# A change to a kernel

A Trainium2 kernel in raw Bass. Each change is traced through the code before it is run; then its result is given, and at the end why.

## The inputs

From the reference program:

~~~python
kernel_name = 'mk_gnn_resnorm_d2_gnn_r8_0943e0'
~~~

The reference program's inputs, by name, type and shape:

~~~text
x: float32 [12500, 64]
src: int32 [200000]
dst: int32 [200000]
edge_attr_32: float32 [200000, 32]
L0_gnn_u: float32 [1]
L0_gnn_W1f: float32 [96, 128]
L0_gnn_b1f: float32 [128]
L0_gnn_W2f: float32 [128, 64]
L0_gnn_b2f: float32 [64]
L0_gnn_W1p: float32 [96, 128]
L0_gnn_b1p: float32 [128]
L0_gnn_W2p: float32 [128, 64]
L0_gnn_b2p: float32 [64]
L0_gnn_Wc1: float32 [128, 128]
L0_gnn_bc1: float32 [128]
L0_gnn_Wc2: float32 [128, 64]
L0_gnn_bc2: float32 [64]
L1_gnn_Wl0: float32 [64, 64]
L1_gnn_bl0: float32 [64]
L1_gnn_Wr0: float32 [64, 64]
L1_gnn_Wl1: float32 [64, 64]
L1_gnn_bl1: float32 [64]
L1_gnn_Wr1: float32 [64, 64]
~~~

## The kernel

This version passes the check below. Parts that the changes do not touch are left out, as marked.

~~~python
from contextlib import ExitStack
import concourse.bass as bass
from concourse import mybir
F32 = mybir.dt.float32
I32 = mybir.dt.int32
F16 = mybir.dt.float16
BF16 = mybir.dt.bfloat16
ALU = mybir.AluOpType
ACT = mybir.ActivationFunctionType
AX_X = mybir.AxisListType.X
P = 128
N = 12500
E = 200000
D = 64
# ... lines 15 to 22 left out
W = 64
NW = N + W
BLOCKS = -(-N // P)
NP = BLOCKS * P
SBG = 15
SBS = 14
PEG = SBG * SBS
SPAN = 512
NA = N + SPAN
POOLG = 13
AHEAD = 4
INDEXED = 40
TABLE = PEG + SBS * POOLG
RANKED = PEG // 2
XB = 7
# ... lines 38 to 43 stand in the diff
NB = 3
ROWS = 12800
PARTS = 4
ZCOLS = ROWS * D // P // PARTS
# ... lines 48 to 56 left out
def build(nc, x, src, dst, ea, W1f, b1f, W2f, b2f, W1p, b1p, W2p, b2p, Wc1, bc1, Wc2, bc2,
          Wl0, bl0, Wr0, Wl1, bl1, Wr1, out):
    future = [nc.dram_tensor(f"future{q}", [ROWS, D], F32).ap() for q in range(TILES)]
    xT = nc.dram_tensor("xT", [D, NW], F32).ap()
    x1 = nc.dram_tensor("x1", [NP, D], F32).ap()
# ... lines 62 to 67 stand in the diff
            return ctx.enter_context(nc.sbuf_tensor(name, shape, dt))
        stage = [ExitStack()]
        def tmp(name, shape, dt=F32):
            return stage[0].enter_context(nc.sbuf_tensor(name, shape, dt))
        stage_sems = []
        def tsem(name):
            stage_sems.append(stage[0].enter_context(nc.semaphore(name)))
            return stage_sems[-1]
# ... lines 76 to 87 left out
        def sem(name):
            return ctx.enter_context(nc.semaphore(name))
        bank = [ps(f"bank{i}", [P, 512]) for i in range(8)]
# ... lines 91 to 98 stand in the diff
        ones = sb("ones", [P, D])
        window = sb("window", [P, W])
        window_i = sb("window_i", [P, W], I32)
        dump = sb("dump", [P, 1])
# ... lines 103 to 105 left out
        iota16 = sb("iota16", [P, SPAN], F16)
# ... lines 107 to 123 left out
        src_i = sb("src_i", [P, TABLE + POOLG, TILES], I32)
# ... lines 125 to 127 left out
        base_i = sb("base_i", [1, TABLE], I32)
# ... lines 129 to 132 left out
        keys = sb("keys", [P, PEG, 3, TILES], F16)
        rank16 = sb("rank16", [P, PEG, TILES], F16)
        meta = sb("meta", [P, SBS + 1, 2, BLOCKS], F16)
# ... lines 136 to 141 stand in the diff
        s_iota = sem("s_iota")
        def row(v):
            return v.rearrange("(a n) -> a n", a=1)
        def col1(v):
            return v.rearrange("(n a) -> n a", a=1)
        WEIGHTS = [
            (w1px[0:D, :], W1p[0:D, :]), (w1px[D:D + 1, :], row(b1p)), (w1fx[:, :], W1f[0:D, :]),
            (w1pe[W:W + DE, :], W1p[D:D + DE, :]), (w2f[:, :], W2f), (w2p[:, :], W2p),
            (b2frow[:, :], row(b2f).to_broadcast([P, D])), (b2pcol[:, :], col1(b2p)),
            (wc1[:, :], Wc1), (bc1col[:, :], col1(bc1)), (wc2[:, :], Wc2), (bc2col[:, :], col1(bc2)),
            (wlr[:, 0, 0:D], Wl0), (wlr[:, 0, D:2 * D], Wr0), (wlr[:, 1, 0:D], Wl1), (wlr[:, 1, D:2 * D], Wr1),
            (blrow[:, 0, :], row(bl0).to_broadcast([CP, D])), (blrow[:, 1, :], row(bl1).to_broadcast([CP, D])),
# ... lines 154 to 163 left out
        blk16 = tmp("blk16", [98, 3, GROUP], F16)
        iota_i = tmp("iota_i", [P, SPAN], I32)
# ... lines 166 to 184 left out
        (s_float, s_ext, s_rel, s_turn, s_turned, s_rowt, s_row, s_clear, s_centre, s_wt, s_wtc, s_wc,
         sA_zero, sA_t, sA_T) = [tsem(f"set{i}") for i in range(15)]
        sA_zeroed = sem("sA_zeroed")
        sA_pad = sem("sA_pad")
        s_blki = tsem("s_blki")
        s_blk16 = tsem("s_blk16")
        s_blkst = tsem("s_blkst")
        s_off = tsem("s_off")
        s_offb = tsem("s_offb")
        s_key = tsem("s_key")
        s_pad = sem("s_pad")
        s_idx = [tsem(f"s_idx{i}") for i in range(2)]
        sA_x = [tsem(f"sA_x{i}") for i in range(XPARTS)]
        sA_xT = [tsem(f"sA_xT{i}") for i in range(XPARTS)]
        with nc.Block() as block:
# ... lines 200 to 216 left out
            def _(pool):
                nc.gpsimd.memset(ident[:, :], 0.0).then_inc(s_iota, 1)
# ... lines 219 to 223 left out
                nc.gpsimd.iota(dump_i[:, :], pattern=[[0, 1]], base=N, channel_multiplier=1).then_inc(s_iota, 1)
                nc.gpsimd.iota(iota_i[:, :], pattern=[[1, SPAN]], base=1, channel_multiplier=0).then_inc(s_iota, 1)
# ... lines 226 to 234 left out
                nc.gpsimd.tensor_copy(dump[:, :], dump_i[:, :]).then_inc(s_const, 1)
                nc.gpsimd.tensor_copy(iota16[:, :], iota_i[:, :])
                def clear_table(q):
                    part = future[q].rearrange("(h p r) d -> h p (r d)", h=PARTS, p=P)
                    for h in range(PARTS):
                        pool.dma_start(part[h].rearrange("p (k n) -> p k n", k=ZREP),
                                       zero[:, :].unsqueeze(1).to_broadcast([P, ZREP, ZCOLS // ZREP])).then_inc(sA_zeroed, 16)
                pool.wait_ge(sA_zero, 1)
                pool.dma_start(xT[:, N:NW], zero[0:D, 0:W]).then_inc(sA_pad, 16)
                pool.dma_start(x1[N:NP, :], zero[0:NP - N, 0:D]).then_inc(sA_pad, 16)
                pool.dma_start(h1[N:NP, :], zero[0:NP - N, 0:D]).then_inc(sA_pad, 16)
# ... lines 246 to 257 left out
                pool.memset(cnt[:, N:NW], 0.0).then_inc(s_clear, 1)
                pool.wait_ge(sA_pad, 48)
            @block.scalar
            def _(act):
# ... lines 262 to 270 left out
                for c in range(CHUNKS):
                    act.wait_ge(sA_t, c + 1)
                    act.copy(natural(xT_all[:, c * CH:(c + 1) * CH]), slots(bank[c % 2][0:D, 0:CH])).then_inc(sA_T, 1)
            @block.tensor
            def _(pe):
# ... lines 276 to 309 left out
                pe.matmul(bank[4][:, 0:PEG], triu[0:1, :], off[:, :], start=True, stop=True).then_inc(s_offb, 1)
# ... lines 311 to 314 left out
                pe.transpose(bank[6][0:D, 2 * H:3 * H], wc2[:, :], ident[:, :]).then_inc(s_wt, 1)
# ... lines 316 to 318 left out
                pe.matmul(bank[7][0:1, D:2 * D], bc2col[:, :], centre[:, :], start=True, stop=True).then_inc(s_wc, 1)
            @block.vector
            def _(dve):
# ... lines 322 to 344 left out
                dve.tensor_tensor(centre[:, :], ident[0:D, 0:D], mean[:, :], ALU.subtract).then_inc(s_centre, 1)
# ... lines 346 to 349 left out
                for c, size in enumerate(LOADS):
                    for to in (rel, src_i):
                        dve.wait_ge(s_turn, k + 1)
                        t = bank[2 + k % 2][:, 0:TILES * size].rearrange("p (q g) -> p q g", q=TILES)
# ... lines 354 to 357 left out
                dve.memset(src_i[:, GROUPS:TABLE + POOLG, :], 0)
                dve.memset(rel[:, GROUPS:TABLE, :], -1.0e6)
                dve.memset(meta[:, :, :, :], 0.0)
                dve.memset(one16[:, :], 1.0)
                dve.memset(keep[:, :], 1.0).then_inc(s_key, 1)
# ... lines 363 to 368 stand in the diff
                dve.tensor_copy(base0[:, 0:GROUPS], bank[4][0:1, 0:GROUPS]).then_inc(s_turned, 1)
                dve.tensor_copy(spans[:, :], bank[5][0:1, 0:GROUPS]).then_inc(s_row, 1)
                dve.wait_ge(s_row, 1)
# ... lines 372 to 377 left out
                dve.tensor_scalar(rounds_i[:, :], more_i[:, :], 1, None, ALU.add).then_inc(s_row, 1)
                dve.wait_ge(s_turned, 10)
                dve.tensor_copy(base[:, :], base0[:, :])
                first = base0[:, 0:PEG].rearrange("a (s g) -> a s g", s=SBS)
                dve.tensor_tensor(off[:, :].rearrange("a (s g) -> a s g", s=SBS), first,
                                  first[:, :, 0:1].to_broadcast([1, SBS, SBG]), ALU.subtract).then_inc(s_off, 1)
# ... lines 384 to 386 left out
                dve.tensor_scalar(keys[:, :, 1, :], part_k[:, :, :], 1, None, ALU.add)
                dve.wait_ge(s_offb, 1)
                dve.tensor_tensor(drel[:, :, :], rel[:, 0:PEG, :], bank[4][:, 0:PEG].unsqueeze(2).to_broadcast([P, PEG, TILES]),
                                  ALU.add).then_inc(s_key, 1)
                dve.wait_ge(s_key, 4)
                dve.tensor_scalar(bad[:, :, :], drel[:, :, :], float(SPAN), 200.0, ALU.is_ge, ALU.mult).then_inc(s_key, 1)
                dve.tensor_scalar(keys[:, :, 2, :], drel[:, :, :], 1.0, 600.0, ALU.add, ALU.min)
                dve.wait_ge(s_key, 5)
                dve.scalar_tensor_tensor(out=keys[:, :, 0, :], in0=bad[:, :, :], scalar=1.0, in1=part_i[:, :, :],
                                         op0=ALU.add, op1=ALU.add)
                dve.wait_ge(s_wt, 1)
                dve.tensor_copy(wc2T[:, :], bank[6][0:D, 2 * H:3 * H]).then_inc(s_wtc, 1)
                turned = bank[6][0:D, 0:4 * D].rearrange("p (l a d) -> p l a d", l=2, a=2)
# ... lines 400 to 402 left out
                dve.tensor_copy(wc2c[:, :], bank[7][:, 0:D])
                dve.tensor_copy(xc[D:D + 1, :], bank[7][0:1, D:2 * D])
# ... lines 405 to 512 left out
        def windows(dve, done):
            dve.tensor_scalar(base_i[:, :], base[:, :], float(N), None, ALU.min).then_inc(done, 1)
# ... lines 515 to 520 left out
        with nc.Fori(0, rounds) as r:
            with nc.Block() as block:
                @block.sync
                def _(sp):
# ... lines 525 to 528 left out
                    def step(g, pair, b, early, ranked):
                        if ranked(0):
# ... lines 531 to 533 left out
                            sp.dma_start(blkb[:, b, :], row_g.to_broadcast([BLOCKS, GROUP])).then_inc(s_blk[b], 16)
# ... lines 535 to 537 left out
                        at = sp.value_load(base_i[0:1, g:g + 1] if isinstance(g, int)
# ... lines 539 to 542 left out
                        sp.dma_start(xwin[:, b, :], xT[:, bass.DynSlice(at, W)]).then_inc(s_win[b], 16)
                    over_groups(sp, step)
                @block.gpsimd
                def _(pool):
                    def gathers(b):
                        for q in range(TILES):
                            pool.indirect_dma_start(
                                out=gbuf[:, b, q, :], out_offset=None, in_=x[:, :],
                                in_offset=bass.IndirectOffsetOnAxis(ap=gidx[:, b, q:q + 1], axis=0)).then_inc(s_gat[b], 16)
                    def scatters(g, b):
# ... lines 553 to 560 left out
                        for q in range(TILES):
                            pool.indirect_dma_start(
                                out=future[q][:, :],
                                out_offset=bass.IndirectOffsetOnAxis(ap=sidx[:, b, q:q + 1], axis=0),
                                in_=sbuf[:, b, q, :], in_offset=None, compute_op=ALU.add).then_inc(s_sc[q], 16)
# ... lines 566 to 583 left out
                def _(dve):
# ... lines 585 to 588 left out
                    dve.memset(meta[:, :, :, :], 0.0).then_inc(s_meta, 1)
# ... lines 590 to 596 left out
                    dve.tensor_scalar(srcm[:, :, :], src_i[:, 0:GROUPS, :], dump[:, 0:1], None, ALU.subtract).then_inc(s_prep, 1)
# ... lines 598 to 600 left out
                    dve.tensor_scalar(srcm[:, :, :], srcm[:, :, :], dump[:, 0:1], None, ALU.add).then_inc(s_prep, 1)
# ... lines 602 to 604 left out
                    def add_sums(g):
                        at = dve.value_load(base_i[0:1, g:g + 1] if isinstance(g, int)
# ... lines 607 to 611 left out
                        dve.tensor_tensor(v, v, psS[:, 0:W], ALU.add).then_inc(s_acc, 1)
                        v = cnt[:, bass.DynSlice(at, W)]
                        dve.tensor_tensor(v, v, psS[0:D, W:2 * W], ALU.add).then_inc(s_acc, 1)
                    def messages(g, b):
                        dve.wait_ge(s_M, g + 1)
                        dve.tensor_tensor(msg[:, b, :, :], psM[:, 0:TILES * D].rearrange("p (q d) -> p q d", q=TILES),
                                          b2frow[:, :].unsqueeze(1).to_broadcast([P, TILES, D]),
                                          ALU.add).then_inc(s_msb, 1)
                        dve.wait_ge(s_away, g + 1)
                        dve.wait_ge(s_eu, 4 * g + 4)
                        dve.scalar_tensor_tensor(out=pick[:, b, :], in0=later[:, b, :], scalar=1.0, in1=away[:, b, :],
                                                 op0=ALU.is_equal, op1=ALU.mult).then_inc(s_pick, 1)
# ... lines 624 to 626 left out
                        dve.tensor_scalar(sidx[:, b, :], pick[:, b, :], dump[:, 0:1], None, ALU.add).then_inc(s_sidx, 1)
                    def front(g, b):
                        dve.tensor_copy(skey[:, b, :], col(srcm, g)).then_inc(s_sm, 1)
                        dve.tensor_tensor(comb[:, b, :, 0:W], window_b,
                                          col(rel, g).unsqueeze(2).to_broadcast([P, TILES, W]),
                                          ALU.is_equal).then_inc(s_oh, 1)
                        dve.wait_ge(s_sm, g + 1)
                        dve.tensor_scalar(away[:, b, :], skey[:, b, :], dump[:, 0:1], None, ALU.subtract).then_inc(s_away, 1)
                    front(0, 0)
                    def count_members(k, pair, b):
# ... lines 637 to 639 left out
                        dve.tensor_scalar(member[:, :], blkb[:, b, :], lane[0:BLOCKS, :], None, ALU.is_equal).then_inc(s_member, 1)
                        if not (isinstance(k, int) and k == 0):
                            dve.tensor_tensor(carry[:, :], count[:, GROUP - 1:GROUP],
                                              keep[0:BLOCKS, k:k + 1] if isinstance(k, int)
                                              else keep[0:BLOCKS, bass.DynSlice(k, 1)], ALU.mult).then_inc(s_carry, 1)
                            dve.wait_ge(s_carry, k)
                        dve.wait_ge(s_member, k + 1)
                        dve.tensor_tensor_scan(count[:, :], member[:, :], member[:, :], carry[:, :],
                                               ALU.add, ALU.max).then_inc(s_count, 1)
# ... lines 649 to 654 left out
                    def places(k):
                        at = slice(k, k + 1) if isinstance(k, int) else bass.DynSlice(k, 1)
# ... lines 657 to 660 left out
                        dve.tensor_copy(keyf[:, :, :], keys[:, at, :, :].rearrange("p a c q -> p (a c) q")).then_inc(s_keyf, 1)
# ... lines 662 to 665 left out
                        for q in range(TILES):
                            dve.tensor_scalar(place[:, q, :], iota16[:, 0:P], rk[:, q:q + 1], None,
                                              ALU.is_equal).then_inc(s_place, 1)
                        dve.wait_ge(s_keyf, k + 1)
                        for q in range(TILES):
                            for c in range(2):
                                dve.tensor_scalar(value[:, q, c, :], iota16[:, 0:BLOCKS], keyf[:, 0, q:q + 1],
                                                  keyf[:, c + 1, q:q + 1], ALU.is_equal, ALU.mult).then_inc(s_place, 1)
                    meta_v = meta[:, :, :, :].rearrange("p s c b -> p (s c b)")
                    def keep_places(k):
                        at = dve.value_load(sbcol[0:1, k:k + 1] if isinstance(k, int)
# ... lines 677 to 680 left out
                        dve.tensor_tensor(v, v, psK, ALU.add).then_inc(s_meta, 1)
# ... lines 682 to 715 left out
                def _(act):
                    def summed(g, b):
# ... lines 718 to 720 left out
                        act.copy(sbuf[:, b, :, :], psD[:, 0:TILES * D].rearrange("p (q d) -> p q d", q=TILES)).then_inc(s_sb, 1)
                    def step(g, pair, b, early, ranked):
# ... lines 723 to 725 left out
                        act.copy(featT[0:W + DE, b, :], psT[0:W + DE, :]).then_inc(s_stk, 1)
                        act.wait_ge(s_W, g + 1)
                        act.copy(wwin[0:W, b, :], psW).then_inc(s_wwin, 1)
                        act.wait_ge(s_X, g + 1)
                        act.copy(srcT[0:D, b, :], psX[0:D, :]).then_inc(s_srcT, 1)
# ... lines 731 to 743 left out
                def _(pe):
                    def sums(g, b, ranked):
                        if not (isinstance(g, int) and g == 0):
                            pe.wait_ge(s_acc, 2 * g)
                        if ranked(2):
                            pe.wait_ge(s_rk, g)
                        if ranked(1):
                            pe.wait_ge(s_own, g + 1)
                            v = own[:, b, :].rearrange("k (p q) -> k q p", q=TILES)
                            for q in range(TILES):
                                last = pe.matmul(psRk[:, q:q + 1], v[:, q, :], one16[0:BLOCKS, :], start=True, stop=True)
                            last.then_inc(s_RK, 1)
                        pe.wait_ge(s_hp, g + 1)
                        for q in range(TILES):
                            pe.matmul(psS[:, 0:W], hidp[:, b, q * P:(q + 1) * P], comb[:, b, q, 0:W],
                                      start=(q == 0), stop=(q == TILES - 1))
                        for q in range(TILES):
                            last = pe.matmul(psS[0:D, W:2 * W], ones[:, :], comb[:, b, q, 0:W],
                                             start=(q == 0), stop=(q == TILES - 1))
                        last.then_inc(s_S, 1)
# ... lines 764 to 843 left out
                    sums(GROUPS - 1, 0, lambda back: False)
# ... lines 845 to 854 left out
        x1_c = x1[0:N, :].rearrange("(c p q) d -> c p (q d)", p=CP, q=CQ)
        h1_c = h1[0:N, :].rearrange("(c p q) d -> c p (q d)", p=CP, q=CQ)
        out_c = out.rearrange("(c p q) d -> c p (q d)", p=CP, q=CQ)
        future_c = [f[0:N, :].rearrange("(c p q) d -> c p (q d)", p=CP, q=CQ) for f in future]
# ... lines 859 to 867 left out
        def per_node(t):
            return t.unsqueeze(2).to_broadcast([CP, CQ, D])
        fut = tmp("fut", [CP, NB, TILES, CQ * D])
        fsum, past, flow, hidc, xT_b, yc, sq, var, rows, spread_b = buffers(
            "c", ("fsum", CP, CQ * D), ("past", D, CH), ("flow", 2 * D, CH), ("hidc", H, CH), ("xTb", D + 1, CH),
            ("yc", CP, CQ * D), ("sq", CP, CQ * D), ("var", CP, CQ), ("rows", CP, CQ * D), ("spread", D, CH))
        ranked = tmp("ranked", [P, PEG, TILES])
# ... lines 875 to 881 stand in the diff
        c_xT = [tsem(f"c_xT{b}") for b in range(NB)]
        c_st = [tsem(f"c_st{b}") for b in range(NB)]
        c_inv_st = [tsem(f"c_inv_st{b}") for b in range(NB)]
        psP, psFu, psH, psO, psTr, psC = bank[0:6]
        psI = bank[6:8]
        with nc.Block() as block:
# ... lines 888 to 908 left out
            def _(pool):
                def sum_tables(c):
# ... lines 911 to 914 left out
                    pool.tensor_tensor(fsum[:, b, :], fut[:, b, 0, :], fut[:, b, 1, :], ALU.add).then_inc(c_s1, 1)
                    pool.wait_ge(c_s1, c + 1)
                    pool.tensor_tensor(fsum[:, b, :], fsum[:, b, :], fut[:, b, 2, :], ALU.add).then_inc(c_s2, 1)
                    pool.wait_ge(c_s2, c + 1)
                    pool.tensor_tensor(fsum[:, b, :], fsum[:, b, :], fut[:, b, 3, :], ALU.add).then_inc(c_sum, 1)
# ... lines 920 to 925 left out
            def _(dve):
                dve.memset(xT_b[D:D + 1, :, :], 1.0).then_inc(c_ones, 1)
                dve.tensor_single_scalar(ranked[:, :, :], rank16[:, :, :], float(P), ALU.is_le).then_inc(c_left, 1)
# ... lines 929 to 931 left out
                dve.tensor_scalar(rel[:, 0:PEG, :], rel[:, 0:PEG, :], float(W), None, ALU.add).then_inc(c_left, 1)
                dve.wait_ge(c_left, 3)
                dve.scalar_tensor_tensor(out=rel[:, 0:PEG, :], in0=placed[:, :, :], scalar=-1.0e6, in1=rel[:, 0:PEG, :],
                                         op0=ALU.mult, op1=ALU.add).then_inc(c_left, 1)
                dve.wait_ge(c_left, 4)
                dve.tensor_reduce(most[:, :], rel[:, :, :].rearrange("p g q -> p (g q)"), AX_X, ALU.max).then_inc(c_left, 1)
                def leftover():
# ... lines 939 to 941 left out
                    dve.tensor_single_scalar(mostrow[:, 1:2], mostrow[:, 0:1], float(W), ALU.is_ge).then_inc(c_left, 1)
                    dve.tensor_scalar(mostrow[:, 2:3], rounds_i[:, :], -1.0, None, ALU.add).then_inc(c_left, 1)
# ... lines 944 to 948 left out
                def past_side(c):
# ... lines 950 to 953 left out
                    dve.scalar_tensor_tensor(out=past[:, b, :], in0=chunk(cnt, c), scalar=b2pcol[:, 0:1],
                                             in1=psP[0:D, 0:CH], op0=ALU.mult, op1=ALU.add).then_inc(c_past, 1)
# ... lines 956 to 972 left out
                def variance(c):
# ... lines 974 to 977 left out
                    dve.tensor_reduce(var[:, b, :], by_slot(sq[:, b, :]), AX_X, ALU.add).then_inc(c_var, 1)
# ... lines 979 to 986 left out
                    dve.tensor_tensor(by_slot(rows[:, b, :]), by_slot(yc[:, b, :]), per_node(var[:, b, :]),
                                      ALU.mult).then_inc(c_rows, 1)
                stages(None, past_side, past_mean, leaky, None, variance, normal)
# ... lines 990 to 995 stand in the diff
                    act.wait_ge(c_F, c + 1)
                    act.copy(natural(flow[D:2 * D, c % NB, :]), slots(psFu[0:D, 0:CH])).then_inc(c_fT, 1)
                def hidden(c):
# ... lines 999 to 1002 left out
                def centred(c):
# ... lines 1004 to 1009 left out
                    act.copy(yc[:, b, :], psO[0:CP, 0:CQ * D]).then_inc(c_yc, 1)
# ... lines 1011 to 1014 left out
                def turned(c):
                    act.wait_ge(c_T, c + 1)
                    act.copy(natural(chunk(acc[D:2 * D, :], c)), slots(psTr[0:D, 0:CH])).then_inc(c_x1T, 1)
                def keep_inverse(c):
# ... lines 1019 to 1022 left out
                    if c >= NB:
                        act.wait_ge(*stored(c_inv_st, c))
                    act.copy(natural(spread_b[:, c % NB, :]), slots(psI[c % 2][0:D, 0:CH])).then_inc(c_spread, 1)
                def spread(c):
# ... lines 1027 to 1035 stand in the diff
                    pe.matmul(psP[0:D, 0:CH], w2p[:, :], chunk(acc, c), start=True, stop=True).then_inc(c_P, 1)
                    if c >= 1:
                        pe.wait_ge(c_max, c)
                    v = natural(chunk(cnt[0:1, :], c))
                    for q in range(CQ):
                        last = pe.transpose(psC[0:CP, q:q + 1], v[:, q, :], ident[0:1, 0:1])
                    last.then_inc(c_C, 1)
                def spread_inverse(c):
# ... lines 1044 to 1046 left out
                    for q in range(CQ):
                        last = pe.transpose(psI[c % 2][0:D, q * CP:(q + 1) * CP], inv[:, c, q:q + 1].to_broadcast([CP, D]),
                                            ident[0:CP, 0:CP])
# ... lines 1050 to 1053 left out
                    for q in range(CQ):
                        last = pe.transpose(psFu[0:D, q * CP:(q + 1) * CP], fsum[:, c % NB, q * D:(q + 1) * D],
                                            ident[0:CP, 0:CP])
# ... lines 1057 to 1074 left out
                def turn_back(c):
# ... lines 1076 to 1078 left out
                    for q in range(CQ):
                        last = pe.transpose(psTr[0:D, q * CP:(q + 1) * CP], rows[:, c % NB, q * D:(q + 1) * D],
                                            ident[0:CP, 0:CP])
# ... lines 1082 to 1084 left out
                pe.wait_ge(c_yc, CHUNKS)
                pe.transpose(psO[0:1, 0:P], most[:, 0:1], ident[:, :]).then_inc(c_mostT, 1)
        next_stage()
        passes = nc.values_load(passes_i[0:1, 0:1], min_val=1, max_val=N // W + 1)
        length = nc.values_load(length_i[0:1, 0:1], min_val=1, max_val=GROUPS)
        ONE_SLOT = [0, 1, 2, 3] * 3 + [2]
        SUM_SLOT = [0, 1, 2] * 4 + [1]
        TAKE = [15 * m // 2 + 5 for m in range(POOLG)]
        def before(slots_, m):
            same = [k for k in range(POOLG) if slots_[k] == slots_[m]]
            at = same.index(m)
            return same[at - 1] - (POOLG if at == 0 else 0)
        ADDS = POOLG + 3
        for layer in range(2):
            oneh = tmp(f"oneh{layer}", [P, 4, TILES, W])
# ... lines 1100 to 1109 stand in the diff
            edge_sems.clear()
            def lsem(name):
                return esem(L + name)
            t_gat = [sem(f"{L}gat{m}") for m in range(POOLG)]
            t_ggat = [sem(f"{L}ggat{q}") for q in range(TILES)]
            t_prep = lsem("prep")
            t_nidx = lsem("nidx")
            t_open = lsem("open")
            t_open2 = lsem("open2")
            t_one = lsem("one")
            t_S = lsem("S")
            t_acc = lsem("acc")
            t_xf = [lsem(f"xf{b}") for b in range(3)]
            t_hi = lsem("hi")
            t_rest = lsem("rest")
            t_mid = lsem("mid")
            t_x = lsem("x")
            t_metaf = lsem("metaf")
# ... lines 1128 to 1148 stand in the diff
                        for m in range(POOLG):
                            if m == 0:
                                pool.wait_ge(t_nidx, i + 1)
                            pool.wait_ge(t_S, POOLG * i + (m + 1))
                            for q in range(TILES):
                                pool.wait_ge(t_at, BLOCKS * i + max((TILES * m + q) * BLOCKS // (TILES * POOLG) - AHEAD, 0) + 1)
                                pool.sem_inc(t_open, 1)
                                pool.indirect_dma_start(
                                    out=gb1[:, m, q, :], out_offset=None, in_=frm[:, :],
                                    in_offset=bass.IndirectOffsetOnAxis(ap=nidx[:, i % 2, m, q:q + 1], axis=0)).then_inc(t_gat[m], 16)
                @block.vector
                def _(dve):
                    def indices(i):
                        dve.tensor_copy(nidx[:, i % 2, :, :], src_i[:, POOLG * i + PEG:POOLG * i + PEG + POOLG, :]).then_inc(t_nidx, 1)
                    dve.sem_inc(t_acc, ADDS)
                    indices(0)
                    dve.tensor_copy(window[:, :], window_i[:, :]).then_inc(t_prep, 1)
                    dve.tensor_copy(base[:, :], base0[:, :]).then_inc(t_prep, 1)
# ... lines 1167 to 1173 stand in the diff
                        dve.tensor_tensor(xf[:, c % 3, :, :], xf[:, c % 3, :, :], pieces[:, own_b, 0:D],
                                          ALU.subtract).then_inc(t_rest, 1)
                        dve.wait_ge(t_mid, c + 1)
# ... lines 1177 to 1191 stand in the diff
                        dve.tensor_tensor(oneh[:, ONE_SLOT[m], :, :], window_b,
                                          rel[:, POOLG * i + PEG + m, :].unsqueeze(2).to_broadcast([P, TILES, W]),
                                          ALU.is_equal).then_inc(t_one, 1)
                    def add_window(at, ps_v, width, i, n):
                        dve.wait_ge(t_acc, ADDS * i + (n + ADDS))
                        v = acc[0:D, bass.DynSlice(at, width)]
                        dve.tensor_tensor(v, v, ps_v, ALU.add).then_inc(t_acc, 1)
# ... lines 1199 to 1232 stand in the diff
                    for c in range(BLOCKS // XB):
                        own_b = slice(c * XB, (c + 1) * XB)
                        act.wait_ge(t_xf[c % 3], 16 * (c // 3 + 1))
# ... lines 1236 to 1267 stand in the diff
                        k = before(SUM_SLOT, m)
                        pe.wait_ge(t_acc, ADDS * i + ((k + 1 + ADDS) if k >= 0 else (k + POOLG + 1)))
# ... lines 1270 to 1288 stand in the diff
                    @block.gpsimd
                    def _(pool):
                        with pool.Fori(0, length) as g:
                            pool.wait_ge(t_nidx, g + 1)
                            pool.sem_inc(t_open, 1)
                            for q in range(TILES):
                                pool.indirect_dma_start(
                                    out=gb1[:, 0, q, :], out_offset=None, in_=frm[:, :],
                                    in_offset=bass.IndirectOffsetOnAxis(ap=nidx[:, 0, 0, q:q + 1], axis=0)).then_inc(t_ggat[q], 16)
                    @block.vector
                    def _(dve):
                        dve.sem_inc(t_acc, 1)
                        dve.tensor_scalar(window[:, :], window[:, :], float(W), None, ALU.add).then_inc(t_prep, 1)
                        dve.tensor_scalar(base[:, :], base[:, :], float(W), None, ALU.add).then_inc(t_prep, 1)
                        dve.wait_ge(t_prep, 2)
                        dve.tensor_scalar(base_i[:, :], base[:, :], float(N), None, ALU.min).then_inc(t_prep, 1)
                        dve.wait_ge(t_prep, 3)
                        with dve.Fori(0, length) as g:
                            dve.tensor_copy(nidx[:, 0, 0, :], src_i[:, bass.DynSlice(g, 1), :].rearrange(
                                "p a q -> p (a q)")).then_inc(t_nidx, 1)
                            dve.tensor_tensor(oneh[:, 0, :, :], window_b,
                                              rel[:, bass.DynSlice(g, 1), :].rearrange(
                                                  "p a q -> p (a q)").unsqueeze(2).to_broadcast([P, TILES, W]),
                                              ALU.is_equal).then_inc(t_one, 1)
                            at = dve.value_load(base_i[0:1, bass.DynSlice(g, 1)], min_val=0, max_val=N)
# ... lines 1314 to 1320 stand in the diff
                            pe.wait_ge(t_one, g + 1)
                            pe.wait_ge(t_acc, g + 1)
                            for q in range(TILES):
# ... lines 1324 to 1330 stand in the diff
            next_stage()
            h_b, hsq, norm, rows = buffers(
                L, ("h", CP, CQ * D), ("hsq", CP, CQ * D), ("norm", CP, CQ), ("rows", CP, CQ * D))
            if layer == 1:
# ... lines 1335 to 1337 left out
            (u_scaled, u_A, u_h, u_hsq, u_n, u_max, u_inv, u_rows, u_T, u_hT, u_y, u_tot, u_mean, u_yc,
             u_ysq, u_sd, u_rs, u_last) = [tsem(f"{L}u{i}") for i in range(18)]
            u_res = [tsem(f"{L}res{b}") for b in range(NB)]
            u_st = [tsem(f"{L}st{b}") for b in range(NB)]
            u_inv_ld = [tsem(f"{L}inv{b}") for b in range(NB)]
            inv_b, = buffers(L + "i", ("inv", D, CH))
            psA = bank[0:2]
            psTr = bank[2:4]
            with nc.Block() as block:
                @block.sync
                def _(sp):
# ... lines 1349 to 1362 left out
                    if layer == 0:
# ... lines 1364 to 1379 left out
                if layer == 1:
                    @block.gpsimd
                    def _(pool):
# ... lines 1383 to 1386 left out
                        def residual(c):
# ... lines 1388 to 1392 left out
                            pool.tensor_tensor(y[:, b, :], rows[:, b, :], res[:, b, :], ALU.add).then_inc(u_y, 1)
# ... lines 1394 to 1403 left out
                def _(dve):
                    def combine(c):
# ... lines 1406 to 1409 left out
                        dve.tensor_tensor(by_slot(h_b[:, b, :]), by_slot(psA[c % 2][0:CP, 0:CQ * D]),
                                          blrow[:, layer, :].unsqueeze(1).to_broadcast([CP, CQ, D]),
                                          ALU.add).then_inc(u_h, 1)
# ... lines 1413 to 1426 left out
                    def mean_y(c):
# ... lines 1428 to 1431 left out
                        dve.tensor_reduce(tot[:, b, :], by_slot(y[:, b, :]), AX_X, ALU.add).then_inc(u_tot, 1)
# ... lines 1433 to 1449 left out
                def _(act):
# ... lines 1451 to 1460 left out
                    def turned(c):
                        act.wait_ge(u_T, c + 1)
                        act.copy(natural(chunk(acc[D:2 * D, :], c)), slots(psTr[c % 2][0:D, 0:CH])).then_inc(u_hT, 1)
# ... lines 1464 to 1522 left out
~~~

## The check

Each version is built for the chip and then run in the instruction-level simulator with its race detector on. The run must end, and the outputs must be finite and agree with the reference within bounds. A version can fail by a data race, a semaphore race, a deadlock, NaN or inf, wrong values, a read of memory that it has not written, or a refusal by the build. The simulator fills memory that was never written with NaN and refuses most reads of bytes that still belong to an earlier tile. The race detector takes semaphore waits and drains, with what follows from them, as order. Queue order serves between TensorE's matmuls and transposes, except in the row-tile case below; on another engine it does not order a compute instruction's write after an earlier compute instruction's read, whatever the distance. It also counts as data races, when nothing orders them, two engines on one PSUM bank and 32-partition quadrant, reads included; two matmuls from different row tiles of one tiling mode into one bank and quadrant; and two Pool instructions in which different Q7 cores both read or both write the same 16 partitions, the cores being counted from each operand's start partition. A wait on an engine's compute instruction covers its earlier compute instructions. Most reads of SBUF or PSUM bytes last written under another tensor's name are refused, padding included.

## Change 1, to the kernel above

~~~diff
--- before.py
+++ after.py
@@ -38,6 +38,12 @@
 XPCS = 3
 RING = 7
 AR = 3
+LEAD = 8
+DR = 14
+PW = XPCS * 64
+STEPS = SBS * BLOCKS
+CHUNKED = STEPS // RING
+MID = 4
 CH = 500
 CP, CQ = 125, 4
 CHUNKS = N // CH
@@ -62,6 +68,7 @@
     h1 = nc.dram_tensor("h1", [NP, D], F32).ap()
     invT = nc.dram_tensor("invT", [D, N], F32).ap()
     blkrow = nc.dram_tensor("blkrow", [PEG, GROUP], F16).ap()
+    lanes = nc.dram_tensor("lanes", [SBS, BLOCKS, P], F16).ap()
     ctx = ExitStack()
     with ctx:
         def sb(name, shape, dt=F32):
@@ -91,8 +98,8 @@
         acc = sb("acc", [P, NA])
         wide = sb("wide", [P, NW])
         cnt = wide[0:D, :]
-        parts16 = wide[:, 0:(BLOCKS * XPCS + 1) * D // 2].bitcast(BF16)
-        pieces = parts16[:, 0:BLOCKS * XPCS * D].rearrange("p (b k) -> p b k", b=BLOCKS)
+        parts16 = wide[:, 0:BLOCKS * XPCS * D // 2].bitcast(BF16)
+        pieces = parts16.rearrange("p (b k) -> p b k", b=BLOCKS)
         ident = sb("ident", [P, P])
         mean = sb("mean", [D, D])
         triu = sb("triu", [P, P])
@@ -136,6 +143,8 @@
         sbcol = sb("sbcol", [1, PEG], I32)
         keep = sb("keep", [P, PEG])
         lane = sb("lane", [P, 1])
+        lane1 = sb("lane1", [P, 1])
+        ident16 = sb("ident16", [P, P], F16)
         one16 = sb("one16", [P, 1], F16)
         s_const = sem("s_const")
         s_weights = sem("s_weights")
@@ -363,6 +372,8 @@
                 dve.wait_ge(s_key, 1)
                 dve.memset(keep[:, :].rearrange("p (s g) -> p s g", s=SBS)[:, :, 0:1], 0.0)
                 dve.tensor_scalar(lane[:, :], dump[:, :], -float(N), None, ALU.add)
+                dve.tensor_scalar(lane1[:, :], dump[:, :], 1.0 - float(N), None, ALU.add)
+                dve.tensor_copy(ident16[:, :], ident[:, :])
                 dve.memset(rel[0:OVERLAP // TILES, GROUPS - 1, :], -1.0e6).then_inc(s_turned, 1)
                 dve.wait_ge(s_rowt, 1)
                 dve.memset(base0[:, GROUPS:TABLE], 0.0)
@@ -875,7 +886,9 @@
         placed = tmp("placed", [P, PEG, TILES])
         most = tmp("most", [P, 1])
         mostrow = tmp("mostrow", [1, 4])
+        lane16 = tmp("lane16", [BLOCKS, SBS, P], F16)
         (c_left, c_mostT) = [tsem(f"c_left{i}") for i in range(2)]
+        (c_turned, c_lane, c_lane_st) = [tsem(f"c_lane{i}") for i in range(3)]
         (c_ones, c_s1, c_s2, c_sum, c_P, c_C, c_past, c_max, c_inv, c_I, c_flow, c_F, c_fT, c_H, c_hb, c_hc, c_O, c_yc,
          c_sq, c_var, c_sd, c_rs, c_rows, c_T, c_x1T, c_spread) = [tsem(f"c_{i}") for i in range(26)]
         c_fut = [tsem(f"c_fut{b}") for b in range(NB)]
@@ -990,6 +1003,13 @@
                 leftover()
             @block.scalar
             def _(act):
+                act.wait_ge(c_turned, 1)
+                for k in range(4):
+                    n = min(4, SBS - 4 * k)
+                    act.copy(lane16[:, 4 * k:4 * k + n, :],
+                             bank[1 + k][0:BLOCKS, 0:n * P].rearrange("b (s p) -> b s p", s=n)).then_inc(c_lane, 1)
+                act.wait_ge(c_lane, 4)
+                act.dma_start(lanes.rearrange("s b p -> b s p"), lane16[:, :, :]).then_inc(c_lane_st, 16)
                 def future_side(c):
                     if c >= NB:
                         act.wait_ge(c_H, c - NB + 1)
@@ -1027,9 +1047,15 @@
                     hidden(c)
                     keep_inverse(c)
                 stages(None, None, future_side, spread, centred, deviation, None, turned)
+                act.wait_ge(c_lane_st, 16)
             @block.tensor
             def _(pe):
+                for i in range(SBS):
+                    last = pe.matmul(bank[1 + i // 4][0:BLOCKS, (i % 4) * P:(i % 4 + 1) * P], meta[:, i, 0, :],
+                                     ident16[:, :], start=True, stop=True)
+                last.then_inc(c_turned, 1)
                 pe.wait_ge(c_ones, 1)
+                pe.wait_ge(c_lane, 4)
                 def past_side(c):
                     if c >= 1:
                         pe.wait_ge(c_past, c)
@@ -1100,10 +1126,11 @@
             gb1 = tmp(f"gb{layer}", [P, POOLG, TILES, D])
             nidx = tmp(f"nidx{layer}", [P, 2, POOLG, TILES], I32)
             xf = tmp(f"xf{layer}", [P, 3, XB, D])
+            laneb = tmp(f"laneb{layer}", [P, 3, RING, P], F16)
             at_src = tmp(f"at_src{layer}", [P, 2, RING, P], BF16)
-            at_dst = tmp(f"at_dst{layer}", [P, RING, SPAN], BF16)
-            dense = tmp(f"dense{layer}", [P, AR, SPAN], BF16)
-            metaf = tmp(f"metaf{layer}", [P, 2, BLOCKS])
+            at_dst = tmp(f"at_dst{layer}", [P, DR, SPAN], BF16)
+            rows16 = tmp(f"rows16{layer}", [P, AR, 2, 4 * D], BF16)
+            metaf = tmp(f"metaf{layer}", [P, BLOCKS])
             midsum = tmp(f"midsum{layer}", [D, SPAN])
             frm = (x1, h1)[layer]
             L = f"L{layer}_"
@@ -1128,21 +1155,35 @@
             t_at = lsem("at")
             t_A = lsem("A")
             t_cp = lsem("cp")
-            t_end = lsem("end")
+            t_pad = lsem("pad")
+            t_src = lsem("src")
+            t_ln = [lsem(f"ln{b}") for b in range(3)]
             t_ap = lsem("ap")
             t_ms = lsem("ms")
             psA = bank[0:AR]
-            psHM = bank[3]
-            psL = bank[4]
-            psG = bank[5:8]
+            psHM = bank[3:5]
+            psL = bank[5:7]
+            def psG(slot):
+                return bank[7][0:D, slot * W:(slot + 1) * W]
             blocks_of = frm.rearrange("(b p) d -> p b d", p=P)
+            def lane_rows(k):
+                row_k = lanes[k // (BLOCKS // RING), (k % (BLOCKS // RING)) * RING:(k % (BLOCKS // RING) + 1) * RING, :]
+                return row_k.rearrange("b p -> (b p)").rearrange("(a n) -> a n", a=1).to_broadcast([P, RING * P])
             with nc.Block() as block:
                 @block.sync
                 def _(sp):
+                    def load_lanes(k):
+                        if k >= 3:
+                            sp.wait_ge(t_src, k - 2)
+                        sp.dma_start(laneb[:, k % 3, :, :].rearrange("p r n -> p (r n)"), lane_rows(k)).then_inc(t_ln[k % 3], 16)
                     for c in range(BLOCKS // XB):
                         if c >= 3:
                             sp.wait_ge(t_x, c - 2)
                         sp.dma_start(xf[:, c % 3, :, :], blocks_of[:, c * XB:(c + 1) * XB, :]).then_inc(t_xf[c % 3], 16)
+                        if c < 3:
+                            load_lanes(c)
+                    for k in range(3, CHUNKED):
+                        load_lanes(k)
                 @block.gpsimd
                 def _(pool):
                     for i in range(SBS):
@@ -1167,7 +1208,7 @@
                     dve.tensor_scalar(base_i[:, :], base0[:, :], float(N), None, ALU.min).then_inc(t_prep, 1)
                     dve.wait_ge(t_prep, 3)
                     dve.tensor_scalar(base[:, 0:PEG], base0[:, 0:PEG], -float(W), None, ALU.add)
-                    dve.memset(parts16[:, BLOCKS * XPCS * D:(BLOCKS * XPCS + 1) * D], 0.0).then_inc(t_end, 1)
+                    dve.memset(rows16[:, :, :, PW:4 * D], 0.0).then_inc(t_pad, 1)
                     for c in range(BLOCKS // XB):
                         own_b = slice(c * XB, (c + 1) * XB)
                         dve.wait_ge(t_hi, c + 1)
@@ -1177,15 +1218,21 @@
                         dve.tensor_tensor(pieces[:, own_b, 2 * D:3 * D], xf[:, c % 3, :, :], pieces[:, own_b, D:2 * D],
                                           ALU.subtract).then_inc(t_x, 1)
                     def sources(k):
-                        dve.tensor_tensor(at_src[:, k % 2, :, :], iota16[:, 0:P].unsqueeze(1).to_broadcast([P, RING, P]),
-                                          metaf[:, 0, k * RING:(k + 1) * RING].unsqueeze(2).to_broadcast([P, RING, P]),
-                                          ALU.is_equal)
-                    def destinations(b):
-                        dve.tensor_scalar(at_dst[:, b % RING, :], iota16[:, :], metaf[:, 1, b:b + 1], None,
+                        dve.wait_ge(t_ln[k % 3], 16 * (k // 3 + 1))
+                        if k >= 2:
+                            dve.wait_ge(t_A, RING * (k - 1))
+                        dve.tensor_scalar(at_src[:, k % 2, :, :], laneb[:, k % 3, :, :], lane1[:, 0:1], None,
+                                          ALU.is_equal).then_inc(t_src, 1)
+                    def destinations(t):
+                        if t >= DR:
+                            dve.wait_ge(t_ap, t - DR + 1)
+                        b = t % BLOCKS
+                        dve.tensor_scalar(at_dst[:, t % DR, :], iota16[:, :], metaf[:, b:b + 1], None,
                                           ALU.is_equal).then_inc(t_at, 1)
                     def places_of(i):
-                        dve.tensor_copy(metaf[:, :, :], meta[:, i, :, :] if isinstance(i, int) else
-                                        meta[:, bass.DynSlice(i, 1), :, :].rearrange("p a c b -> p (a c) b")).then_inc(t_metaf, 1)
+                        if i >= 1:
+                            dve.wait_ge(t_at, BLOCKS * i)
+                        dve.tensor_copy(metaf[:, :], meta[:, i, 1, :]).then_inc(t_metaf, 1)
                         dve.wait_ge(t_metaf, i + 1)
                     def compare(i, m):
                         dve.wait_ge(t_S, POOLG * i + (before(ONE_SLOT, m) + 1 + POOLG))
@@ -1199,34 +1246,38 @@
                     def add_sums(i, m):
                         at = dve.value_load(base_i[0:1, POOLG * i + PEG + m:POOLG * i + PEG + m + 1], min_val=0, max_val=N)
                         dve.wait_ge(t_S, POOLG * i + (m + 1 + POOLG))
-                        add_window(at, psG[SUM_SLOT[m]][0:D, 0:W], W, i, m)
+                        add_window(at, psG(SUM_SLOT[m]), W, i, m)
+                    def add_dense(i):
+                        at = dve.value_load(base_i[0:1, SBG * i:SBG * i + 1], min_val=0, max_val=N)
+                        dve.wait_ge(t_ap, BLOCKS * i + BLOCKS)
+                        add_window(at, psL[i % 2][0:D, :], SPAN, i, POOLG)
+                        add_window(at, psHM[i % 2][0:D, :], SPAN, i, POOLG + 1)
+                        dve.wait_ge(t_ms, i + 2)
+                        add_window(at, midsum[:, :], SPAN, i, POOLG + 2)
                     places_of(0)
                     sources(0)
-                    for b in range(RING):
-                        destinations(b)
+                    for t in range(LEAD):
+                        destinations(t)
                     for i in range(SBS):
                         for b in range(BLOCKS):
+                            t = BLOCKS * i + b
                             for m in range(POOLG):
                                 if b == TAKE[m] - 5:
                                     compare(i, m)
-                            dve.wait_ge(t_A, BLOCKS * i + (b + 1))
-                            if b == BLOCKS - RING:
-                                dve.wait_ge(t_at, BLOCKS * i + BLOCKS)
+                            if t % RING == 0 and t // RING + 1 < CHUNKED:
+                                sources(t // RING + 1)
+                            if b + LEAD == BLOCKS and i + 1 < SBS:
                                 places_of(i + 1)
-                            if b % RING == 0:
-                                sources((b // RING + 1) % (BLOCKS // RING))
-                            destinations((b + RING) % BLOCKS)
+                            if t + LEAD < STEPS:
+                                destinations(t + LEAD)
+                            if b == MID and i >= 1:
+                                add_dense(i - 1)
                             for m in range(POOLG):
                                 if b == TAKE[m] + 2:
                                     add_sums(i, m)
                             if b == INDEXED and i < SBS - 1:
                                 indices(i + 1)
-                        at = dve.value_load(base_i[0:1, SBG * i:SBG * i + 1], min_val=0, max_val=N)
-                        dve.wait_ge(t_ap, BLOCKS * i + BLOCKS)
-                        add_window(at, psL[0:D, :], SPAN, i, POOLG)
-                        add_window(at, psHM[0:D, :], SPAN, i, POOLG + 1)
-                        dve.wait_ge(t_ms, i + 2)
-                        add_window(at, midsum[:, :], SPAN, i, POOLG + 2)
+                    add_dense(SBS - 1)
                 @block.scalar
                 def _(act):
                     act.sem_inc(t_ms, 1)
@@ -1236,32 +1287,45 @@
                         act.copy(pieces[:, own_b, 0:D], xf[:, c % 3, :, :]).then_inc(t_hi, 1)
                         act.wait_ge(t_rest, c + 1)
                         act.copy(pieces[:, own_b, D:2 * D], xf[:, c % 3, :, :]).then_inc(t_mid, 1)
-                    for i in range(SBS):
-                        for b in range(BLOCKS):
-                            act.wait_ge(t_A, BLOCKS * i + (b + 1))
-                            act.copy(dense[:, b % AR, :], psA[b % AR][:, :]).then_inc(t_cp, 1)
+                    def middle(i):
                         act.wait_ge(t_acc, ADDS * i + ADDS)
                         act.wait_ge(t_ap, BLOCKS * i + BLOCKS)
-                        act.copy(midsum[:, :], psHM[D:2 * D, :]).then_inc(t_ms, 1)
+                        act.copy(midsum[:, :], psHM[i % 2][D:2 * D, :]).then_inc(t_ms, 1)
+                    for j in range(STEPS // 2):
+                        act.wait_ge(t_A, 2 * j + 2)
+                        act.copy(rows16[:, j % AR, :, 0:PW],
+                                 psA[j % AR][:, 0:2 * PW].rearrange("p (h k) -> p h k", h=2)).then_inc(t_cp, 1)
+                        if j % (BLOCKS // 2) == 2 and j > 2:
+                            middle(j // (BLOCKS // 2) - 1)
+                    middle(SBS - 1)
                 @block.tensor
                 def _(pe):
                     pe.sem_inc(t_S, POOLG)
-                    def adjacency(i, b):
-                        pe.wait_ge(t_at, BLOCKS * i + (b + 1))
-                        pe.matmul(psA[b % AR][:, :], at_src[:, (b // RING) % 2, b % RING, :], at_dst[:, b % RING, :],
-                                  start=True, stop=True).then_inc(t_A, 1)
-                    def apply(i, b):
-                        pe.wait_ge(t_cp, BLOCKS * i + (b + 1))
-                        if b == 0:
-                            pe.wait_ge(t_acc, ADDS * i + (ADDS - 1))
-                            pe.wait_ge(t_ms, i + 1)
-                        if b == 0:
-                            pe.wait_ge(t_x, 1)
-                            pe.wait_ge(t_end, 1)
-                        if b % XB == XB - 1 and b < BLOCKS - 1:
-                            pe.wait_ge(t_x, b // XB + 2)
-                        pe.matmul(psHM[:, :], pieces[:, b, 0:2 * D], dense[:, b % AR, :], start=(b == 0), stop=(b == BLOCKS - 1))
-                        pe.matmul(psL[:, :], parts16[:, (b * XPCS + 2) * D:(b * XPCS + 4) * D], dense[:, b % AR, :],
+                    def rows_of(t):
+                        b = t % BLOCKS
+                        j = t // 2
+                        if t % RING == 0:
+                            pe.wait_ge(t_src, t // RING + 1)
+                        if t < BLOCKS and b % XB == 0:
+                            pe.wait_ge(t_x, b // XB + 1)
+                        if t % 2 == 0 and j >= AR:
+                            pe.wait_ge(t_cp, j - AR + 1)
+                        pe.matmul(psA[j % AR][:, (t % 2) * PW:(t % 2 + 1) * PW], at_src[:, (t // RING) % 2, t % RING, :],
+                                  pieces[:, b, :], start=True, stop=True).then_inc(t_A, 1)
+                    def apply(t):
+                        i, b = t // BLOCKS, t % BLOCKS
+                        j = t // 2
+                        if t % 2 == 0:
+                            pe.wait_ge(t_cp, j + 1)
+                        if t == 0:
+                            pe.wait_ge(t_pad, 1)
+                        pe.wait_ge(t_at, t + 1)
+                        if b == 0 and i >= 2:
+                            pe.wait_ge(t_acc, ADDS * (i - 1) + ADDS - 1)
+                            pe.wait_ge(t_ms, i)
+                        pe.matmul(psHM[i % 2][:, :], rows16[:, j % AR, t % 2, 0:2 * D], at_dst[:, t % DR, :],
+                                  start=(b == 0), stop=(b == BLOCKS - 1))
+                        pe.matmul(psL[i % 2][:, :], rows16[:, j % AR, t % 2, 2 * D:4 * D], at_dst[:, t % DR, :],
                                   start=(b == 0), stop=(b == BLOCKS - 1)).then_inc(t_ap, 1)
                     def sums(i, m):
                         pe.wait_ge(t_one, POOLG * i + (m + 1))
@@ -1270,19 +1334,19 @@
                         pe.wait_ge(t_gat[m], 64 * i + 64)
                         pe.sem_inc(t_open2, 1)
                         for q in range(TILES):
-                            last = pe.matmul(psG[SUM_SLOT[m]][0:D, 0:W], gb1[:, m, q, :], oneh[:, ONE_SLOT[m], q, :],
+                            last = pe.matmul(psG(SUM_SLOT[m]), gb1[:, m, q, :], oneh[:, ONE_SLOT[m], q, :],
                                              start=(q == 0), stop=(q == TILES - 1))
                         last.then_inc(t_S, 1)
-                    for i in range(SBS):
-                        for b in range(BLOCKS):
-                            adjacency(i, b)
-                            if b >= 2:
-                                apply(i, b - 2)
-                            for m in range(POOLG):
-                                if b == TAKE[m]:
-                                    sums(i, m)
-                        apply(i, BLOCKS - 2)
-                        apply(i, BLOCKS - 1)
+                    for j in range(STEPS // 2 + 1):
+                        if j < STEPS // 2:
+                            rows_of(2 * j)
+                            rows_of(2 * j + 1)
+                        if j >= 1:
+                            for t in (2 * j - 2, 2 * j - 1):
+                                apply(t)
+                                for m in range(POOLG):
+                                    if t % BLOCKS == TAKE[m]:
+                                        sums(t // BLOCKS, m)
             clear(edge_sems)
             with nc.Fori(0, passes) as r:
                 with nc.Block() as block:
@@ -1314,7 +1378,7 @@
                             dve.wait_ge(t_acc, g + 1)
                             dve.wait_ge(t_S, g + 1)
                             v = acc[0:D, bass.DynSlice(at, W)]
-                            dve.tensor_tensor(v, v, psG[0][0:D, 0:W], ALU.add).then_inc(t_acc, 1)
+                            dve.tensor_tensor(v, v, psG(0), ALU.add).then_inc(t_acc, 1)
                     @block.tensor
                     def _(pe):
                         with pe.Fori(0, length) as g:
@@ -1324,7 +1388,7 @@
                                 pe.wait_ge(t_ggat[q], r * (16 * GROUPS) + (16 * g + 16))
                             pe.sem_inc(t_open, 1)
                             for q in range(TILES):
-                                last = pe.matmul(psG[0][0:D, 0:W], gb1[:, 0, q, :], oneh[:, 0, q, :],
+                                last = pe.matmul(psG(0), gb1[:, 0, q, :], oneh[:, 0, q, :],
                                                  start=(q == 0), stop=(q == TILES - 1))
                             last.then_inc(t_S, 1)
                 clear(edge_sems)
~~~

### Trace

1. Inventory, in diff order.
- Constants: LEAD=8, DR=14, PW=192, STEPS=14*98=1372, CHUNKED=196, MID=4.
- DRAM `lanes` [14, 98, 128] F16; `parts16` loses its 64-column tail.
- `lane1` and `ident16` are added, written in the setup by DVE.
- Node stage: `lane16`, `c_turned`, `c_lane`, `c_lane_st`; PE writes banks 1 to 4, ACT copies them out and stores `lanes`.
- Layer buffers: `laneb`, `at_dst` with 14 slots, `rows16` for `dense`, `metaf` with one half; `t_end` becomes `t_pad`; `t_src` and `t_ln` are new.
- PSUM: `psA` banks 0-2, `psHM` banks 3,4, `psL` banks 5,6. `psG(slot)` is now three 64-column slices of bank 7, partitions 0:64; it was banks 5, 6 and 7.
- Queues: SP loads lanes; DVE has `sources(k)`, `destinations(t)`, `add_dense(i)`; ACT has pair copies and `middle`; PE has `rows_of`, `apply` and a new order of `sums`. The leftover loops use `psG(0)`.

2. Are the lane tables right and written before use? `meta[:, i, 0, :]` is [128, 98] and `ident16` is [128, 128], so each output is [98, 128]. Four of them fill one bank of 512 columns; k=3 has n=2. PE then holds `pe.wait_ge(c_lane, 4)`, so bank 1 (`psFu`) is not overwritten under ACT's reads. The store waits for `c_lane` 4, and the block ends after `act.wait_ge(c_lane_st, 16)`. The values come from `keys[:, :, 1, :]`, which is `part_k + 1`, and `lane1` is dump - 12500 + 1 = p + 1. Both sides are small integers, exact in F16. Chunk k=14 reads `lanes[1, 0:7]`, which is t=98..104, as `rows_of` expects.

3. Can `laneb` or `at_src` be overwritten early? `load_lanes(3)` waits `t_src` 1, which is `sources(0)`, the last reader of slot 0. `sources(2)` waits `t_A` 7, after rows 0..6 read slot 0. For k=195 the wait is `t_A` 1358, covering chunk 193. Only one load is in flight per `t_ln[b]`, since the next one is gated by the consumer. These slots hold.

4. Slots of `at_dst`, `rows16` and `psA`. `destinations(14)` waits `t_ap` 1, which is `apply(0)`. ACT's copy j=3 waits `t_A` 8. Rows 6 and 7 are issued in loop j=3, after `apply(0)` and `apply(1)` of loop 1, and the Trainium skill's TensorE page says matmuls complete in program order; slot 0 is free. `rows_of(6)` waits `t_cp` 1, so bank 0 has been copied. The padding columns 192..255 come from the memset under `t_pad`, waited at t=0. Columns 0:384 of `psA` fit a bank, and each matmul stands alone, so its start flag destroys no sum.

5. `metaf`: at b=90, `places_of(i + 1)` waits `t_at` 98(i+1), and `destinations(98i+97)` was issued at b=89. No self-wait arises, and the next destination reads the new values.

6. Dense banks. At i=2, b=0 PE waits `t_acc` 16+15=31. The initial 16 plus 13 sums plus two dense adds of superblock 0 give 31, so both reads are finished. `t_ms` 2 is the initial 1 plus `middle(0)`. `middle(1)` waits `t_acc` 32, which includes the midsum add of 0. DVE reads partitions 0:64 and ACT 64:128 of `psHM`, which are different quadrants.

7. Is there a deadlock? At DVE t=102, `add_dense(0)` needs `middle(0)`, at ACT j=51, hence `t_A` 104. Rows 102 and 103 lie in chunk 14, issued at t=91. `destinations(t+8)` needs `apply(t-6)`, whose inputs were issued earlier. `add_sums(i, m)` at TAKE[m]+2 needs PE past t=TAKE[m]; the rows ahead reach at most TAKE[m]+3, whose chunk was issued by TAKE[m]-4. No cycle is found.

8. Bank 7. Does anything keep PE's write of one slot away from DVE's read of another? Take i=0 with TAKE = 5, 12, 20, ... DVE at b=7 issues, in this order: `compare(0, 1)` (TAKE[1]-5=7), `sources(2)`, `destinations(15)`, then `add_sums(0, 0)` (TAKE[0]+2=7). The last waits `t_S` 14 and reads `psG(0)`, bank 7, partitions 0:64, columns 0:64.

9. PE's `sums(0, 1)` comes after `apply(12)` in loop j=7 and writes `psG(1)`, bank 7, the same partitions, columns 64:128. Its waits are:
- `t_one` 2: `compare(0, 1)`, ahead of the read in DVE order;
- `t_acc`: `before(SUM_SLOT, 1)` is 12-13=-1, so the value is -1+13+1=13, met by `dve.sem_inc(t_acc, ADDS)`;
- `t_gat[1]` 64: the gathers need at most `t_at` 13-4+1=10, which is `destinations(9)` at b=1, and an initial `t_S`;
- earlier on PE, `rows_of(14)` waits `t_src` 3, `sources(2)`, again ahead of the read;
- `apply(12)` waits `t_at` 13, issued at b=4, and `t_cp` 7, ACT's copy gated only by `t_A` 14.
None of them covers `add_sums(0, 0)`.

10. Does the other direction order it? DVE's waits on PE before the read go up to `t_S` 14 (`sums(0, 0)`), `t_A` 7 and `t_ap` 2. None requires `sums(0, 1)` to be finished, so the pair is unordered both ways. The disjoint columns do not help: the PSUM page says a PE write and a VectorE access to one bank and quadrant collide even at disjoint columns. With gap 8, as for m=2, `compare` at b=15 follows `add_sums(0, 1)` at b=14, so `t_one` does order that pair. The gap-7 pairs recur (m=3: compare at 22, add of m=2 at 22), and no chunk wait is seen to close m=1.

11. Remaining places. The leftover loops use only slot 0 and alternate through `t_acc` and `t_S`. `tensor_scalar` with F16 input, fp32 pointer scalar and BF16 output in SBUF is legal. SBUF grows by about 12.5 KB in the layer stage; the total cannot be formed because the allocations are partly left out.

12. Weighing: arithmetic, slot reuse and progress close on the printed lines. The open item is merging three `psG` banks into bank 7 while keeping a three-deep slot wait. The forecast is a data race reported on bank 7, between PE's `sums(0, 1)` and DVE's `add_sums(0, 0)`, in layer 0.

Verdict before the run: it fails with a data race (chance of passing: 5 in 100).

### Result

The version failed with a data race.

~~~text
PsumBankConflict: PSUM bank conflict (core 0): PE WRITE(bank7) and the earlier DVE READ(bank7) both use PSUM bank 7, partitions 0-31, and nothing orders them: the earlier instruction is DVE instruction #10404 and engine PE is only synchronized with DVE instructions through #10402.
Prior Instruction I-10296 : DVE TensorTensor out=[dt.float32@acc_set:R[DVE_tmp_10299][[13012, 64], [1, 64]]] in=[dt.float32@acc_set:R[DVE_tmp_10299][[13012, 64], [1, 64]], dt.float32@bank7_set:[[512, 64], [1, 64]]] op=AluOpType.add  update:S[L0_acc]++1
Current Instruction I-18756 :  PE Matmult out=[dt.float32@bank7_set+64:[[512, 64], [1, 64]]] in=[dt.float32@oneh0_set+256:[[1024, 128], [1, 64]], dt.float32@gb0_set+256:[[3328, 128], [1, 64]]] start_tensor_calc=True stop_tensor_calc=False tile_size=(128, 64) tile_position=(0, 0) 
~~~

## Trying a fix

Steps 8 to 10 found it: `bank7_set+64`, `oneh0_set+256` and `gb0_set+256` are `sums(0, 1)` with q=0, and the DVE read at `bank7_set` column 0 is `add_sums(0, 0)`. In one shared bank each `sums` must wait for the add just before it, in whatever slot.

~~~diff
--- before.py
+++ after.py
@@ -1330,5 +1330,5 @@
                     def sums(i, m):
                         pe.wait_ge(t_one, POOLG * i + (m + 1))
-                        k = before(SUM_SLOT, m)
+                        k = m - 1
                         pe.wait_ge(t_acc, ADDS * i + ((k + 1 + ADDS) if k >= 0 else (k + POOLG + 1)))
                         pe.wait_ge(t_gat[m], 64 * i + 64)
~~~

`sums(i, m)` now waits `t_acc` 16i+16+m, or 16i+13 at m=0, which is exactly the preceding sum add; `add_dense(i - 1)` counts only after that. The added risk is a deadlock, but that add stands at DVE b=TAKE[m]-5 or -6, behind `destinations` needing only applies up to about TAKE[m]-11; the m=0 add stands at b=97. A second fault hidden by this early stop, or wrong values, remains possible. Chance of passing: 86 in 100.

The patched version passed the check.

The run confirms that the `t_acc` wait orders the bank 7 pair and that no deadlock or second fault appears; the patched version was not run on a chip. It cures the fault, giving up the overlap in which PE writes one slot while DVE still reads another; three slots remain, but no longer let sums run ahead. The operands give m=1 and q=0 for the write and slot 0 for the read; that both belong to i=0, and that the read is the add of m=0, comes from the order argument in steps 8 to 10, not from the message.

## Why change 1 failed

The deciding rule is in the Trainium skill's PSUM page: a PE write and a VectorE read of one bank and quadrant conflict even on disjoint columns. Before the change each slot of `psG` had a bank of its own in `bank[5:8]`, so `before(SUM_SLOT, m)`, a wait for the last add of the same slot, also covered the bank. The page measures wrong data and error 1004, so a chip would be harmed whenever the accesses overlap; not run there.

The trace in hindsight. Steps 8 to 10 decided it, with the right pair, and their numbers agree with the code. The doubt whether some other wait orders the pair is settled by the message's "nothing orders them". Step 11 left the SBUF total open; the version built and reached this check. The deadlock and slot-reuse steps are supported by the patched version's pass, which keeps `AR = 3`, the three slots and every other line of the change.

To carry over. When PSUM slots that had separate banks are packed into one bank, check each engine's accesses to any slot against the other engines' accesses, reads included, to all slots of that bank in the same 32-partition quadrants, because waits counted per slot can leave neighbouring slots unordered.
